# A change to a kernel

A Trainium2 kernel in raw Bass. Each change is traced through the code before it is run; then its result is given, and at the end why.

## The inputs

From the reference program:

~~~python
kernel_name = 'mk_gnn_resnorm_d2_gnn_r32_d7b6f4'
~~~

The reference program's inputs, by name, type and shape:

~~~text
x: float32 [3125, 64]
src: int32 [100000]
dst: int32 [100000]
edge_attr_16: float32 [100000, 16]
L0_gnn_W_att: float32 [64, 16]
L0_gnn_W_i: float32 [64, 64]
L0_gnn_b_i: float32 [64]
L0_gnn_W_j: float32 [64, 64]
L0_gnn_b_j: float32 [64]
L0_gnn_W_v: float32 [64, 64]
L0_gnn_b_v: float32 [64]
L0_gnn_res_dense_W: float32 [3, 64, 64]
L0_gnn_res_dense_b: float32 [3, 64]
L0_gnn_res_res_W: float32 [3, 64, 64]
L0_gnn_res_res_b: float32 [3, 64]
L0_gnn_gate: float32 [64]
L1_gnn_l1_wq: float32 [64, 128]
L1_gnn_l1_bq: float32 [128]
L1_gnn_l1_wk: float32 [64, 128]
L1_gnn_l1_bk: float32 [128]
L1_gnn_l1_wv: float32 [64, 128]
L1_gnn_l1_bv: float32 [128]
L1_gnn_l1_ws: float32 [64, 64]
L1_gnn_l1_bs: float32 [64]
L1_gnn_l2_wq: float32 [64, 128]
L1_gnn_l2_bq: float32 [128]
L1_gnn_l2_wk: float32 [64, 128]
L1_gnn_l2_bk: float32 [128]
L1_gnn_l2_wv: float32 [64, 128]
L1_gnn_l2_bv: float32 [128]
L1_gnn_l2_ws: float32 [64, 64]
L1_gnn_l2_bs: float32 [64]
~~~

## The kernel

This version passes the check below. Parts that the changes do not touch are left out, as marked.

~~~python
from contextlib import ExitStack
import concourse.bass as bass
from concourse import mybir
N = 3125
E = 100000
F = 64
R = 16
P = 125
NT = N // P
G = 8
EP = 128
EJ = -(-E // (EP * 2 * G)) * 2 * G
NG = EJ // G
SHORT = E // EP
LONGS = E - EP * SHORT
TAILG = SHORT // G
assert SHORT + 1 <= EJ and TAILG == NG - 1 and LONGS % 16 == 0
HALF = (NT + 1) // 2
HC = HALF * P
LC = HC // 5
CH = 7
LOADS = 2 * 7 + 2
BLK = 4
MW = 112
D = BLK * MW
ND = CH * D
ON = ND // MW
QN = 5
QUINTS = NT // QN
SLOTS = 28
# ... lines 31 to 44 left out
GAP_SCALE = 4.09
GAP_BIAS = -97.2
POOLED = [k for k in range(1, CH * NT // 5) if k % 5 in (0, 2, 4)]
STEEPED = [k for k in range(CH * NT // 5) if k not in POOLED]
assert SLOTS == NT + LEAD and EARLY + 7 == JPP == NT - 4 and NT + JLEAD == EARLY
# ... lines 50 to 55 stand in the diff
NF = len(FETCHED)
KB = 112
HI = 5
LO = N // HI
LOW = LO + 7
# ... lines 61 to 68 stand in the diff
FLOOR = -1e20
HEADS = 2
EXP_LN_SET = 6
ATT = CH * NT
def build(nc, x, src, dst, edge_attr, W_att, W_i, b_i, W_j, b_j, W_v, b_v, rd_W, rd_b, rr_W, rr_b, gate,
          wq1, bq1, wk1, bk1, wv1, bv1, ws1, bs1, wq2, bq2, wk2, bk2, wv2, bv2, ws2, bs2, out):
    f32 = mybir.dt.float32
    f16 = mybir.dt.float16
# ... lines 77 to 82 left out
    xj_dram = nc.dram_tensor("xj_rows", [N, F], f32, kind="Internal").ap()
    cnt_dram = nc.dram_tensor("edge_counts", [128 * FILLS * FILL, 1], f32, kind="Internal").ap()
    key_dram = nc.dram_tensor("tile_keys", [EJ, EP], f32, kind="Internal").ap()
    target_dram = nc.dram_tensor("fetch_targets", [NG, NF * 5 * EP], f16, kind="Internal").ap()
    cnt_fills = cnt_dram.rearrange("(p a b) o -> p a (b o)", p=128, a=FILLS)
    cnt_rows = cnt_dram[0:N * ND, :].rearrange("(t p d) o -> p t (d o)", p=P, t=NT)
    ctx = ExitStack()
    with ctx:
# ... lines 91 to 94 left out
        def sem(name):
            if name not in sems:
                sems[name] = ctx.enter_context(nc.semaphore(name))
            return sems[name]
        T = sb("scores", SLOTS * HEADS * D)
# ... lines 100 to 102 left out
        hTt = sb("h_features", ND)
# ... lines 104 to 112 left out
        ident = sb("identity", 128)
        small = sb("small", 224)
        halfc = sb("half_column", 1)
        PS = ctx.enter_context(nc.psum_tensor("PS", [128, 8, 512], f32))
# ... lines 117 to 121 left out
        BD = grid(SKt, 9, 0, 128)
        BDraw = grid(T, 9, 0, 128)
        xT2 = CL[:, 4600:4600 + HC]
        M = kTt[:, 0:HC]
        Z = qTt[:, 0:HC]
        LG = Vt[:, 0:HC]
        XA = hTt[:, 0:HC]
        XJ = T[:, 1200:1200 + HC]
# ... lines 130 to 138 left out
        def taken16(n, dt):
            return taken((n + 1) // 2).bitcast(dt)
        gx = [X1t[:, u * G * F:(u + 1) * G * F] for u in range(2)]
        f8 = [taken(G * R), taken(G * R)]
        fT = taken(EP)
        Wblk = taken(G * F)
        low = hTt[:, HC:HC + (2 * ROUND - 1) * EP]
        low_pairs = taken((2 * ROUND - 1) * EP // 2)
        lowh = PS[:, 5, :].bitcast(bf16)[:, 0:(2 * ROUND - 1) * EP]
# ... lines 148 to 154 stand in the diff
        key_rows = [taken(G * EP) for _ in range(2)]
        key_turned = grid(Rt, EJ // KB, 0, EP, KB)
        o = take(R)
        Watt = T[0:F, o:o + R]
        o = take(F)
        WattT = T[0:R, o:o + F]
        iota_i = taken(LOW).bitcast(i32)
        iota_h = taken16(LOW, f16)
        msg, left = (Ht[:, u * G * F:(u + 1) * G * F] for u in range(2))
        pieces = taken16(PIECES * G * F, bf16).rearrange("p (i c) -> p i c", i=PIECES)
        onehot = taken16(G * LOW, bf16).rearrange("p (s c) -> p s c", s=G)
        spread = taken16(G * PIECES * HI * F, bf16).rearrange("p (s i h f) -> p s i h f", s=G, i=PIECES, h=HI)
        last_fifth = spread[:, :, :, HI - 1, :]
        src_i = taken(EJ).bitcast(i32)
        dst_o = take(EJ)
        dst_i = T[:, dst_o:dst_o + EJ].bitcast(i32)
        hi_all, lo_all, key_all, trash_all = (taken(EJ) for _ in range(4))
        at[0] = max(at[0], 11600)
        cnt_all = taken(EJ)
        cidx_all = taken(EJ).bitcast(i32)
        assert at[0] <= SLOTS * HEADS * D, at[0]
        srcf_all, dstf_all = cnt_all, trash_all
# ... lines 177 to 181 left out
        moved, weight, los, keyc = (col(G) for _ in range(4))
        hi_is = col(HI * G).rearrange("p (k s) -> p k s", k=HI)
        hi_k = col(HI * G).rearrange("p (k s) -> p k s", k=HI)
# ... lines 185 to 189 left out
        hi_now = col(NF * HI)
        lane_i = col(1).bitcast(i32)
        lane = col(1)
        rest = XJ[0:P, 0:NT * F].rearrange("p (h c f) -> p c h f", h=HI, c=5)
        rows_f32 = XJn[:, 0:NT, :].rearrange("p (h c) f -> p c h f", c=5)
        third = PIECES * HI * F // 2
# ... lines 196 to 203 stand in the diff
        RM, MB = (t[0:P, :].rearrange("p (h d) -> p h d", h=HEADS) for t in (Rt, MBt))
        RP = PS[0:P, 6:8, 0:D]
        C5 = [CL[0:P, r * QN * D:(r + 1) * QN * D].rearrange("p (t d) -> p t d", t=QN) for r in range(CBUFS)]
        qT, kT = qTt[:, :], kTt[:, :]
        V = Vt[0:P, :].rearrange("p (t h c) -> p t h c", t=NT, h=HEADS)
# ... lines 209 to 255 left out
        AO, DEN = PS[:, 4, 0:D], PS[:, 5, 0:D]
# ... lines 257 to 268 left out
        def load_features(eng, g, u):
            for q, width, rows in edge_parts(edge_attr):
                v = rows.rearrange("(p j) r -> p (j r)", p=q.stop - q.start)
                n = G * R
                if isinstance(g, int) and g == TAILG:
                    n = (width - g * G) * R
                eng.dma_start(f8[u][q, 0:n], v[:, bass.ds(g * (G * R), n)]).then_inc(sem(f"f_loaded{u}"), 16)
        def load_keys(eng, g, u):
            eng.dma_start(key_rows[u].rearrange("p (o c) -> p o c", o=1),
                          key_dram.rearrange("(g s) e -> g (s e)", s=G)[bass.ds(g, 1), :].unsqueeze(0).to_broadcast([EP, 1, G * EP])
                          ).then_inc(sem(f"keys_loaded{u}"), 16)
        def load_targets(eng, g, u):
            eng.dma_start(target_rows[u].rearrange("p (o c) -> p o c", o=1),
                          target_dram[bass.ds(g, 1), :].unsqueeze(0).to_broadcast([P, 1, NF * 5 * EP])).then_inc(sem(f"targets_loaded{u}"), 16)
        def load_weights(eng, h):
            eng.wait_ge(sem("bd_zeroed"), 1)
            q = slice(64 * h, 64 * h + 64)
            for i, w in enumerate((W_i, W_j, W_v)):
# ... lines 287 to 289 left out
            for i, b in enumerate((b_i, b_j, b_v, gate)):
# ... lines 291 to 295 left out
        def _(sp):
            xv = x.rearrange("(t p) f -> p t f", p=P)
            for q in (slice(0, SPLIT), slice(SPLIT, P)):
                sp.dma_start(X[q, :, 0, :], xv[q, 0:HALF, :]).then_inc(sem("x_loaded"), 16)
                sp.dma_start(X[q, 0:NT - HALF, 1, :], xv[q, HALF:NT, :]).then_inc(sem("x_loaded"), 16)
            load_weights(sp, 0)
            sp.wait_ge(sem("edges_padded"), 2)
            for a, dest in ((src, src_i), (dst, dst_i)):
                for q, width, keys in edge_parts(a):
                    sp.dma_start(dest[q, 0:width], keys.rearrange("(p j) -> p j", p=q.stop - q.start)
                                 ).then_inc(sem("edges_loaded"), 16)
            sp.dma_start(Watt, W_att).then_inc(sem("watt_loaded"), 16)
            for u in range(2):
# ... lines 309 to 314 stand in the diff
            for l, (wq, bq, wk, bk, wv, bv, ws, bs) in enumerate(layers):
                for w, dest in ((wq, wq_(l)), (wk, wk_(l)), (wv, wv_(l)), (ws, ws_(l))):
                    sp.dma_start(dest, w).then_inc(sem("layer_weights"), 16)
                for b, i in ((bq, 12 + l), (bk, 14 + l)):
                    sp.dma_start(BC[:, i:i + 1], b.rearrange("(f o) -> f o", o=1)).then_inc(sem("layer_weights"), 16)
                sp.dma_start(BR[:, 128 * l:128 * l + 128], bv.rearrange("(o f) -> o f", o=1).to_broadcast([128, 128])).then_inc(sem("layer_weights"), 16)
            sp.dma_start(BC[F:128, 16:17], layers[0][7].rearrange("(f o) -> f o", o=1)).then_inc(sem("layer_weights"), 16)
            sp.dma_start(BR[:, 256:320], layers[1][7].rearrange("(o f) -> o f", o=1).to_broadcast([128, F])).then_inc(sem("layer_weights"), 16)
            sp.wait_ge(sem("count_added"), 16 * EJ)
            def load(k):
                c, g = k // QUINTS % CH, k % QUINTS
                if k == CBUFS - 1:
                    sp.wait_ge(sem("y_ready"), 5)
                if CBUFS <= k < CH * QUINTS + CBUFS:
                    sp.wait_ge(sem("gaps_stored"), 32 * (k - CBUFS + 1))
                if k >= CBUFS:
                    sp.wait_ge(sem("scored"), QN * (k - CBUFS + 1))
                for q in (slice(0, SPLIT), slice(SPLIT, P)):
                    sp.dma_start(C5[k % CBUFS][q], cnt_rows[q, g * QN:(g + 1) * QN, c * D:(c + 1) * D]).then_inc(sem(f"count_loaded{k % CBUFS}"), 16)
            def store(k):
                c, g = k // QUINTS, k % QUINTS
                if k in POOLED:
                    sp.wait_ge(sem("gap_taken"), POOLED.index(k) + 1)
                else:
                    sp.wait_ge(sem("steepened"), STEEPED.index(k) + 1)
                for q in (slice(0, SPLIT), slice(SPLIT, P)):
                    sp.dma_start(cnt_rows[q, g * QN:(g + 1) * QN, c * D:(c + 1) * D], C5[k % CBUFS][q]).then_inc(sem("gaps_stored"), 16)
            sp.wait_ge(sem("sum_blocks"), 1)
# ... lines 343 to 346 left out
            sp.wait_ge(sem("result_ready"), 1)
            full = N // MW
            sp.dma_start(out[0:full * MW, :].rearrange("(t p) f -> p t f", p=MW), O[:, 0:full, :]).then_inc(sem("stored"), 16)
            sp.dma_start(out[full * MW:N, :], O[0:N - full * MW, full, :]).then_inc(sem("stored"), 16)
            sp.wait_ge(sem("stored"), 32)
        @block.gpsimd
        def _(pool):
            nc.gpsimd.memset(BDraw, 0.0).then_inc(sem("bd_zeroed"), 1)
            nc.gpsimd.iota(src_i[:, SHORT:EJ], pattern=[[0, EJ - SHORT]], base=N, channel_multiplier=0).then_inc(sem("edges_padded"), 1)
            nc.gpsimd.memset(T[:, dst_o + SHORT:dst_o + EJ], 0.0).then_inc(sem("edges_padded"), 1)
            nc.gpsimd.memset(ident[:, :], 0.0).then_inc(sem("ident_zeroed"), 1)
# ... lines 358 to 360 left out
            nc.gpsimd.memset(Wblk, 0.0).then_inc(sem("wblk_zeroed"), 1)
            nc.gpsimd.memset(cfill, EMPTY).then_inc(sem("fills_set"), 1)
            nc.gpsimd.iota(iota_i, pattern=[[1, LOW]], base=0, channel_multiplier=0).then_inc(sem("iota_set"), 1)
            nc.gpsimd.memset(low, float(EARLIER)).then_inc(sem("low_set"), 1)
            pool.wait_ge(sem("low_set"), 1)
            nc.gpsimd.affine_select(out=low, in_=low, compare_op=ALU.is_gt, fill=1.0, base=(ROUND - 1) * EP,
                                    pattern=[[-1, (2 * ROUND - 1) * EP]], channel_multiplier=1).then_inc(sem("low_ready"), 1)
            nc.gpsimd.iota(trash_i, pattern=[[EP, ROUND]], base=N * ND, channel_multiplier=1).then_inc(sem("trash_iota"), 1)
# ... lines 369 to 401 left out
            pool.wait_ge(sem("indexed"), 2 * NG)
# ... lines 403 to 405 left out
            def normalize(g):
                pool.wait_ge(sem("sums_out"), 2 * (g + 1))
                pool.wait_ge(sem("sums_inverted"), 2 * (g + 1))
                nc.gpsimd.tensor_tensor(AOn, AOn, DN, ALU.mult).then_inc(sem("normalized"), 1)
# ... lines 410 to 416 left out
            for g in range(2 * CH):
# ... lines 418 to 432 left out
                if g == JOIN - 1:
                    normalize(g)
                    for b in range(7):
# ... lines 436 to 438 left out
                        nc.gpsimd.tensor_tensor(v, v, BR[0:P, 128:256].unsqueeze(1).to_broadcast([P, n, 128]), ALU.add).then_inc(sem("v_biased"), 1)
            normalize(LAST)
        @block.scalar
        def _(act):
            ssp_n, lin_n = [0], [0]
            def load_exp_ln():
                act.add_instruction(mybir.InstLoadActFuncSet(name=nc.get_next_instruction_name(), engine=mybir.EngineType.Activation, act_func_set_id=EXP_LN_SET, ins=[], outs=[]))
            load_exp_ln()
            load_weights(act, 1)
            def ssp(z):
                k = ssp_n[0]
                ssp_n[0] += 1
                act.wait_ge(sem("ssp_done"), k)
                nc.scalar.activation(LG, z, ACT.Abs).then_inc(sem("ssp_abs"), 1)
                act.wait_ge(sem("ssp_abs"), k + 1)
                nc.scalar.activation(LG, LG, ACT.Exp, scale=-1.0).then_inc(sem("ssp_exp"), 1)
                act.wait_ge(sem("ssp_exp"), k + 1)
                nc.scalar.activation(LG, LG, ACT.Ln, scale=0.5, bias=halfc[:, :]).then_inc(sem("ssp_ln"), 1)
            def lin_bias(b):
                lin_n[0] += 1
                act.wait_ge(sem("lin_done"), lin_n[0])
                act.wait_ge(sem("ssp_done"), ssp_n[0])
                nc.scalar.activation(five(Z), lin5, ACT.Identity, bias=BC[:, b:b + 1]).then_inc(sem("lin_used"), 1)
                act.wait_ge(sem("lin_used"), lin_n[0])
            act.wait_ge(sem("x_blocks"), 1)
            nc.scalar.activation(xT2[:, 0:1500].rearrange("p (a b) -> p a b", a=3), pairs[0], ACT.Copy).then_inc(sem("xT_copied"), 1)
            nc.scalar.activation(xT2[:, 1500:HC].rearrange("p (a b) -> p a b", a=1), pairs[1], ACT.Copy).then_inc(sem("xT_copied"), 1)
            act.wait_ge(sem("xT_copied"), 2)
            act.wait_ge(sem("half_set"), 1)
            ssp(xT2)
            act.wait_ge(sem("bd_in_psum"), 1)
            nc.scalar.activation(BD[:, 0:8, :].rearrange("p (a b) c -> p a (b c)", a=2), PS[:, 4:6, :], ACT.Copy).then_inc(sem("bd_ready"), 1)
            nc.scalar.activation(BD[:, 8, :], PS[:, 6, 0:128], ACT.Copy).then_inc(sem("bd_ready"), 1)
            act.wait_ge(sem("watt_in_psum"), 1)
            nc.scalar.activation(WattT, PS[0:R, 7, 0:F], ACT.Copy).then_inc(sem("wattT_copied"), 1)
            lin_bias(1)
            ssp(Z)
            act.wait_ge(sem("xj_in_psum"), 1)
            for h in range(2):
                nc.scalar.activation(XJn[:, HALF * h:HALF * h + 12, :].rearrange("p (a b) f -> p a b f", a=3),
                                     PS[0:P, 0:3, :].rearrange("p a (b h f) -> p a b h f", h=2, f=F)[:, :, :, h, :],
# ... lines 480 to 509 stand in the diff
                act.wait_ge(sem("left1"), g + 1)
                nc.scalar.activation(pieces[:, 1, :], left, ACT.Copy).then_inc(sem("piece2"), 1)
                act.wait_ge(sem("piece3"), g + 1)
                for s in range(G):
                    if s == 2 and not last:
                        copy_fT(g + 1)
                    if not isinstance(g, int) or g:
                        act.wait_ge(sem("tile_summed"), G * (g - 1) + s + 1)
                    nc.scalar.activation(last_fifth[:, s], pieces[:, :, s * F:(s + 1) * F], ACT.Copy, scale=hi_is[:, VHI, s:s + 1]
                                         ).then_inc(sem("last_fifth_spread"), 1)
            def load_edges(g, u):
                act.wait_ge(sem("matched"), G * (g - 1))
# ... lines 522 to 532 stand in the diff
                load_edges(u + 2, u)
                load_features(act, u + 3, 1 - u)
            with act.Fori(1, NG // 2 - 2) as k:
                for u in range(2):
                    edge_group(2 * k + u, False)
                    load_edges(2 * k + u + 2, u)
                    load_features(act, 2 * k + u + 3, 1 - u)
            for u in range(4):
                edge_group(NG - 4 + u, u == 3)
                if u < 2:
                    load_edges(NG - 2 + u, u)
                if u == 0:
                    load_features(act, NG - 1, 1)
            for k in range(4):
                for a in range(5):
                    n = 5 * k + a
                    if k < 3:
                        act.wait_ge(sem("block_biased"), n + 1)
                        nc.scalar.activation(cols(LG, a), cols(Z, a), ACT.Abs).then_inc(sem("block_abs"), 1)
                    else:
                        act.wait_ge(sem("residual_added"), 10 + a + 1)
                        nc.scalar.activation(cols(LG, a), cols(M, a), ACT.Abs).then_inc(sem("block_abs"), 1)
# ... lines 555 to 559 left out
            for h in range(2):
                nc.scalar.activation(H[:, HALF * h:HALF * h + 12, :].rearrange("p (a b) f -> p a b f", a=3),
                                     PS[0:P, 0:3, :].rearrange("p a (b h f) -> p a b h f", h=2, f=F)[:, :, :, h, :],
                                     ACT.Copy).then_inc(sem("y_nodes"), 1)
            nc.scalar.activation(H[:, 12, :], PS[0:P, 3, 0:F], ACT.Copy).then_inc(sem("y_nodes"), 1)
# ... lines 565 to 590 left out
            def copy_v(b):
                n = min(4, NT - 4 * b)
                act.wait_ge(sem("v_in_psum"), 7 + b + 1)
                nc.scalar.activation(V[:, 4 * b:4 * b + n].rearrange("p t h c -> p t (h c)"),
                                     PS[0:P, 4 + b % 2, 0:n * 128].rearrange("p (t c) -> p t c", t=n), ACT.Copy).then_inc(sem("v_copied"), 1)
            def spread(g):
                act.wait_ge(sem("max_in_psum"), g + 1)
                nc.scalar.activation(MB, PS[0:P, 6:8, 0:D], ACT.Copy).then_inc(sem("max_spread"), 1)
# ... lines 599 to 602 left out
            def copy_sums(g):
# ... lines 604 to 606 left out
                nc.scalar.activation(AOn, AO, ACT.Copy).then_inc(sem("sums_out"), 1)
            def copy_spread(g):
                act.wait_ge(sem("sums_spread"), g + 1)
                nc.scalar.activation(DN, DEN, ACT.Copy).then_inc(sem("spread_copied"), 1)
# ... lines 611 to 613 left out
            def begin_max(g):
                act.wait_ge(sem("scored"), g * NT + 1)
                act.wait_ge(sem("max_spread"), g)
                nc.scalar.activation(RP, Ts[:, g * NT % SLOTS], ACT.Copy).then_inc(sem("max_begun"), 1)
# ... lines 618 to 666 left out
        def _(dve):
            ssp_n, lin_n = [0], [0]
            def ssp(z, dest):
                ssp_n[0] += 1
                dve.wait_ge(sem("ssp_ln"), ssp_n[0])
                nc.vector.scalar_tensor_tensor(dest, z, 0.0, LG, ALU.max, ALU.add).then_inc(sem("ssp_done"), 1)
            chain = [0]
            def link(ins):
                chain[0] += 1
                ins.then_inc(sem("vector_chain"), 1)
                dve.wait_ge(sem("vector_chain"), chain[0])
# ... lines 678 to 681 left out
            for k in range(HI):
                nc.vector.memset(hi_k[:, k, :], float(k)).then_inc(sem("hi_numbers"), 1)
            dve.wait_ge(sem("trash_iota"), 1)
            link(nc.vector.tensor_copy(trash, trash_i))
            dve.wait_ge(sem("iota_set"), 1)
# ... lines 687 to 716 stand in the diff
                if not first:
                    dve.wait_ge(sem("count_added"), 16 * G * (h - 1))
                nc.vector.tensor_copy(cidx[u], cidx_all[:, bass.ds(h * G, G)]).then_inc(sem("counts_staged"), 1)
                nc.vector.tensor_copy(cnt[u], cnt_all[:, bass.ds(h * G, G)]).then_inc(sem("counts_staged"), 1)
            def stage_keys(g):
                nc.vector.tensor_copy(keyc, key_all[:, bass.ds(g * G, G)]).then_inc(sem("key_columns"), 1)
            def match(g, s, u):
# ... lines 724 to 726 left out
                nc.vector.scalar_tensor_tensor(ranked[:, s % 2, :], key_rows[u][:, r * ROUND * EP:(r + 1) * ROUND * EP], keyc[:, s:s + 1],
                                               lowh[:, EP * (ROUND - 1 - e):EP * (2 * ROUND - 1 - e)], ALU.is_equal, ALU.mult,
                                               accum_out=weight[:, s:s + 1]).then_inc(sem("matched"), 1)
            def await_keys(g, u, k):
                dve.wait_ge(sem("key_columns"), g + 1)
                dve.wait_ge(sem(f"keys_loaded{u}"), 16 * (k + 1))
            def index_counts(g):
                sl = bass.ds(g * G, G)
                dve.wait_ge(sem("matched"), G * (g + 1))
# ... lines 736 to 742 stand in the diff
                    dve.wait_ge(sem("rows_in_psum"), NF * g)
                nc.vector.tensor_scalar(target_oh[:, 5 * f:5 * f + 5, :].rearrange("p c e -> p (c e)"),
                                        target_rows[u][:, f * 5 * EP:(f + 1) * 5 * EP], lane[0:P], None, ALU.is_equal
                                        ).then_inc(sem("target_matched"), 1)
            def stage_his(g):
                if not isinstance(g, int) or g:
                    dve.wait_ge(sem("rows_taken"), NF * HI * g)
                nc.vector.tensor_copy(hi_now, hi_matches[:, bass.ds(g * (NF * HI), NF * HI)]).then_inc(sem("hi_staged"), 1)
            def take_fifth(g, f, k, u):
                b = FETCHED[f]
                to = gx[u][:, b * F:(b + 1) * F]
                part = rows_out[:, k * F:(k + 1) * F]
                his = hi_now[:, f * HI + k:f * HI + k + 1]
                if k == 0:
                    dve.wait_ge(sem("hi_staged"), g + 1)
                    dve.wait_ge(sem("rows_in_psum"), NF * g + f + 1)
                    nc.vector.tensor_scalar(to, part, his, None, ALU.mult).then_inc(sem("rows_taken"), 1)
                else:
                    dve.wait_ge(sem("rows_taken"), HI * (NF * g + f) + k)
                    nc.vector.scalar_tensor_tensor(to, part, his, to, ALU.mult, ALU.add).then_inc(sem("rows_taken"), 1)
            def match_low(g, s, first):
                if not first:
                    dve.wait_ge(sem("tile_summed"), G * (g - 1) + s + 1)
                nc.vector.tensor_scalar(onehot[:, s, :], iota_h, los[:, s:s + 1], None, ALU.is_equal).then_inc(sem("low_matched"), 1)
            def compute(g, u, k, first, counts, last, end):
                sl = bass.ds(g * G, G)
                if not isinstance(g, int) or g:
                    dve.wait_ge(sem("last_fifth_spread"), G * g)
                nc.vector.tensor_copy(los, lo_all[:, sl]).then_inc(sem("rows_staged"), 1)
                nc.vector.tensor_tensor(hi_is, hi_all[:, sl].unsqueeze(1).to_broadcast([EP, HI, G]), hi_k, ALU.is_equal
                                        ).then_inc(sem("rows_staged"), 1)
                dve.wait_ge(sem(f"gathered{u}"), 16 * (G - NF) * (k + 1))
                dve.wait_ge(sem("rows_taken"), NF * HI * (g + 1))
                dve.wait_ge(sem("g_in_psum"), g + 1)
                nc.vector.tensor_tensor(msg, gx[u], PS[:, 6, :], ALU.mult).then_inc(sem("messages"), 1)
# ... lines 778 to 793 left out
                for s in range(G):
                    if s >= 4:
                        match_low(g, s, first)
                    for h in range(HI):
                        if h < VHI:
                            nc.vector.tensor_scalar(spread[:, s, :, h, :], pieces[:, :, s * F:(s + 1) * F], hi_is[:, h, s:s + 1], None, ALU.mult
# ... lines 800 to 806 left out
                    match(g + 1, s, 1 - u)
                    if s in (0, 2):
                        match_target(g + 1, s // 2, 1 - u, k + u)
                    if s == 2:
                        stage_his(g + 1)
# ... lines 812 to 848 stand in the diff
                    take_fifth(0, f, h, 0)
            def edge_group(g, u, k, first=False, counts=None, last=False, end=False):
                if not end:
                    stage_keys(g + 1)
                compute(g, u, k, first, counts, last, end)
            for g in range(BEHIND):
                edge_group(g, g % 2, g // 2, g == 0, None if g < BEHIND - 2 else g == BEHIND - 2)
            with dve.Fori(BEHIND // 2, NG // 2 - 1) as k:
                for u in range(2):
                    edge_group(2 * k + u, u, k, counts=False)
            for u in range(2):
                edge_group(NG - 2 + u, u, NG // 2 - 1, last=True, end=u == 1)
            dve.wait_ge(sem("tile_summed"), G * NG)
            nc.vector.memset(AGG[:, HALF - 1, 1, :], 0.0).then_inc(sem("pad_zeroed"), 1)
            copies = 0
            for b in range(HI):
                for h in range(2):
                    his = [k for k in range(HI) if (HI * k + b >= HALF) == h]
                    j = HI * his[0] + b - HALF * h
                    nc.vector.tensor_copy(AGG[:, j:j + HI * (len(his) - 1) + 1:HI, h, :], sums[b][:, his[0]:his[-1] + 1, :]
# ... lines 869 to 874 left out
            nc.vector.tensor_tensor(M[:, 0:1500].rearrange("p (a b) -> p a b", a=3), M[:, 0:1500].rearrange("p (a b) -> p a b", a=3),
                                    pairs[0], ALU.add).then_inc(sem("m_part"), 1)
            nc.vector.tensor_tensor(M[:, 1500:HC], M[:, 1500:HC], PS[:, 3, 0:P], ALU.add).then_inc(sem("m_part"), 1)
            dve.wait_ge(sem("m_part"), 2)
            dve.sem_inc(sem("m_updated"), 1)
            for k in range(3):
# ... lines 881 to 884 left out
                for a in range(5):
                    dve.wait_ge(sem("block_ln"), 5 * k + a + 1)
                    nc.vector.scalar_tensor_tensor(cols(XA, a), cols(Z, a), 0.0, cols(LG, a), ALU.max, ALU.add).then_inc(sem("block_ssp"), 1)
# ... lines 888 to 891 left out
            for a in range(5):
                dve.wait_ge(sem("block_ln"), 15 + a + 1)
                nc.vector.scalar_tensor_tensor(cols(XA, a), cols(M, a), 0.0, cols(LG, a), ALU.max, ALU.add).then_inc(sem("block_ssp"), 1)
# ... lines 895 to 902 left out
            def layernorm(k, rows, total, squares, var, dest):
# ... lines 904 to 909 left out
                nc.vector.tensor_scalar(var, var, 1.0 / F, 1e-5, ALU.mult, ALU.add).then_inc(sem("ln_var"), 1)
# ... lines 911 to 915 left out
            nc.vector.memset(hTt[0:F, N:ND], 0.0).then_inc(sem("hT_cleared"), 1)
            dve.wait_ge(sem("layer_weights"), 16 * LOADS)
            nc.vector.tensor_scalar(BC[:, 12:14], BC[:, 12:14], 0.125, None, ALU.mult).then_inc(sem("bias_scaled"), 1)
# ... lines 919 to 921 left out
            for h in range(HEADS):
                q = slice(F * h, F * h + F)
                nc.vector.tensor_scalar(halves[q, :], ident[q, q], 0.5, None, ALU.mult).then_inc(sem("patterns_set"), 1)
# ... lines 925 to 978 left out
            def outputs(c):
                dve.wait_ge(sem("projected"), CH + c + 1)
                nc.vector.tensor_tensor(O[:, BLK * c:BLK * c + BLK, :], PS[0:MW, part_bank, 0:BLK * F].rearrange("p (t f) -> p t f", t=BLK),
                                        BR[0:MW, 256:320].unsqueeze(1).to_broadcast([MW, BLK, F]), ALU.add).then_inc(sem("attended"), 1)
# ... lines 983 to 990 left out
            for g in range(2 * CH + 1):
                if g == JOIN:
# ... lines 993 to 1003 left out
                    nc.vector.tensor_copy(WL[0:F, 384:448], ident[0:F, 0:F]).then_inc(sem("skip_set"), 1)
# ... lines 1005 to 1025 left out
        def _(pe):
            lin_n = [0]
            def lin(w, v):
                pe.wait_ge(sem("lin_used"), lin_n[0])
                lin_n[0] += 1
                for a in range(5):
                    ins = nc.tensor.matmul(PS[:, a, 0:LC], BD[:, w, :], v[:, a * LC:(a + 1) * LC], start=True, stop=True)
                ins.then_inc(sem("lin_done"), 1)
# ... lines 1034 to 1036 left out
            def to_features(a, name):
                for j in range(HALF):
                    ins = nc.tensor.transpose(block_at[j], a[:, j, :, :].rearrange("p h f -> p (h f)"), ident[0:P, 0:P])
                ins.then_inc(sem(name), 1)
            def to_nodes(a, name):
                for j in range(HALF):
                    ins = nc.tensor.transpose(node_at[j], a[:, j * P:(j + 1) * P], ident[:, :])
                ins.then_inc(sem(name), 1)
            to_features(X, "x_blocks")
            pe.wait_ge(sem("weights_loaded"), 16 * 22)
            for i in range(9):
                ins = nc.tensor.transpose(PS[:, 4 + i // 4, (i % 4) * 128:(i % 4 + 1) * 128], BDraw[:, i, :], ident[:, :])
            ins.then_inc(sem("bd_in_psum"), 1)
            pe.wait_ge(sem("watt_loaded"), 16)
            nc.tensor.transpose(PS[0:R, 7, 0:F], Watt, ident[0:F, 0:F]).then_inc(sem("watt_in_psum"), 1)
# ... lines 1052 to 1073 stand in the diff
                pe.wait_ge(sem("rows_taken"), NF * HI * g)
                nc.tensor.transpose(PS[:, 7, 0:EP], f8[u], ident[:, :]).then_inc(sem("fT_in_psum"), 1)
            def filters(g):
                pe.wait_ge(sem("fT_copied"), g + 1)
                pe.wait_ge(sem("messages"), g)
                nc.tensor.matmul(PS[:, 6, :], fT, Wblk, start=True, stop=True).then_inc(sem("g_in_psum"), 1)
            def fetch_rows(g, f):
                pe.wait_ge(sem("target_matched"), NF * g + f + 1)
                pe.wait_ge(sem("fT_copied"), g + 1)
                pe.wait_ge(sem("rows_taken"), HI * (NF * g + f))
                for c in range(5):
                    for i in range(PIECES):
                        ins = nc.tensor.matmul(rows_out, target_oh[:, 5 * f + c, :], table[c][:, i].rearrange("p h f -> p (h f)"),
                                               start=c == 0 and i == 0, stop=c == 4 and i == PIECES - 1)
                ins.then_inc(sem("rows_in_psum"), 1)
            def sum_tile(g, s, first):
# ... lines 1090 to 1092 left out
                for b in range(HI):
                    for i in range(PIECES):
                        ins = nc.tensor.matmul(PS[:, b, 0:HI * F], onehot[:, s, b * P:b * P + 128], spread[:, s, i].rearrange("p h f -> p (h f)"),
                                               start=first and s == 0 and i == 0, stop=False, skip_group_check=True)
                ins.then_inc(sem("tile_summed"), 1)
            def edge_group(g, u, k, first, last):
                for s in range(G):
                    sum_tile(g, s, first)
                    if last:
                        continue
                    if s == 0:
                        turn_features(g + 1, 1 - u, k + u)
                    if s in (1, 3):
# ... lines 1106 to 1117 stand in the diff
                for u in range(2):
                    edge_group(2 * k + u, u, k, False, False)
            for u in range(2):
                edge_group(NG - 2 + u, u, NG // 2 - 1, False, u == 1)
            pe.wait_ge(sem("sums_ready"), 1)
            to_features(AGG, "sum_blocks")
            pe.wait_ge(sem("m_updated"), 1)
            for k in range(3):
                for a in range(5):
                    if k:
                        pe.wait_ge(sem("residual_added"), 5 * (k - 1) + a + 1)
                    nc.tensor.matmul(product(2 * k, a), BD[:, 3 + k, :], cols(M, a), start=True, stop=True).then_inc(sem("product_done"), 1)
                for a in range(5):
                    pe.wait_ge(sem("block_ssp"), 5 * k + a + 1)
                    nc.tensor.matmul(product(2 * k + 1, a), BD[:, 6 + k, :], cols(XA, a), start=True, stop=True).then_inc(sem("product_done"), 1)
            for a in range(5):
                pe.wait_ge(sem("block_ssp"), 15 + a + 1)
                nc.tensor.matmul(product(6, a), BD[:, 2, :], cols(XA, a), start=True, stop=True).then_inc(sem("product_done"), 1)
            pe.wait_ge(sem("y_ready"), 5)
            to_nodes(Z, "y_in_psum")
            pe.wait_ge(sem("layer_weights"), 16 * LOADS)
            pe.wait_ge(sem("h_ready"), 1)
            for b in range(7):
                n = min(4, NT - 4 * b)
                for t in range(n):
                    ins = nc.tensor.transpose(PS[0:F, b, t * P:(t + 1) * P], X1[:, 4 * b + t, :], ident[0:P, 0:P])
                ins.then_inc(sem("h_block"), 1)
            pe.wait_ge(sem("hT_copied"), 7)
            pe.wait_ge(sem("hT_cleared"), 1)
            for c in range(CH):
                for j, (w, copied) in enumerate(((wk_(0), "k_copied"), (wq_(0), "q_copied"))):
# ... lines 1149 to 1151 left out
            for b in range(7):
                if b >= 2:
                    pe.wait_ge(sem("v_copied"), b - 1)
                for t in range(4 * b, min(4 * b + 4, NT)):
                    ins = nc.tensor.matmul(PS[0:P, 6 + b % 2, t % 4 * 128:(t % 4 + 1) * 128], h_(0, t * P, P), wv_(0), start=True, stop=True)
                ins.then_inc(sem("v_in_psum"), 1)
# ... lines 1158 to 1165 left out
            def next_v(b):
                if b >= 2:
                    pe.wait_ge(sem("v_copied"), 7 + b - 1)
                for t in range(4 * b, min(4 * b + 4, NT)):
                    to = PS[0:P, 4 + b % 2, t % 4 * 128:(t % 4 + 1) * 128]
                    ins = nc.tensor.matmul(to, h_(1, t * P, P), wv_(1), start=True, stop=True)
                ins.then_inc(sem("v_in_psum"), 1)
            def scores(g, i):
# ... lines 1174 to 1180 left out
                for h in range(HEADS):
                    q = slice(F * h, F * h + F)
                    ins = nc.tensor.matmul(score_slot[slot_of(g, i)][:, h, :], kT[q, i * P:(i + 1) * P], qT[q, c * D:(c + 1) * D], start=True, stop=True)
                ins.then_inc(sem("scores_in_psum"), 1)
            def move_max(g):
                pe.wait_ge(sem("max_run"), (g + 1) * (NT - 1))
                for q in range(BLK * HEADS):
                    ins = nc.tensor.transpose(PS[0:MW, 6 + q // BLK, q % BLK * P:(q % BLK + 1) * P], Rt[0:P, q * MW:(q + 1) * MW], ident[0:P, 0:P])
                ins.then_inc(sem("max_moved"), 1)
            def spread_max(g):
                pe.wait_ge(sem("max_ready"), g + 1)
                for q in range(BLK * HEADS):
                    ins = nc.tensor.matmul(PS[0:P, 6 + q // BLK, q % BLK * MW:(q % BLK + 1) * MW], mrow[:, q:q + 1].to_broadcast([MW, P]),
                                           ident[0:MW, 0:MW], start=True, stop=True)
                ins.then_inc(sem("max_in_psum"), 1)
            def weighted(g, i):
# ... lines 1197 to 1207 left out
                for e in range(i - i % 2, i + 1):
                    for h in range(HEADS):
                        q = 2 * (e % 2) + h
                        ins = nc.tensor.matmul(DEN[32 * q:32 * q + 32, :], ones, Ts[:, (n - i + e) % SLOTS, h, :],
# ... lines 1212 to 1216 left out
            def project(g):
# ... lines 1218 to 1224 left out
                for q in range(BLK):
                    to, a = PS[0:MW, part_bank, q * F:(q + 1) * F], c * D + q * MW
                    nc.tensor.matmul(to, AOn[:, q * MW:(q + 1) * MW], halves, start=True, stop=False)
                    ins = nc.tensor.matmul(to, hTt[:, a:a + MW], skip_and_ws, start=False, stop=True)
# ... lines 1229 to 1318 left out
~~~

## The check

Each version is built for the chip and then run in the instruction-level simulator with its race detector on. The run must end, and the outputs must be finite and agree with the reference within bounds. A version can fail by a data race, a semaphore race, a deadlock, NaN or inf, wrong values, a read of memory that it has not written, or a refusal by the build. The simulator fills memory that was never written with NaN and refuses most reads of bytes that still belong to an earlier tile.

## Change 1, to the kernel above

~~~diff
--- before.py
+++ after.py
@@ -50,6 +50,7 @@
 assert ND >= N and D <= 512 and MW <= P
 FILLS = 50
 EARLY_FILLS = 8
+FIRST_FILLS = 3
 ROUND = 4
 FILL = -(-(N * ND + ROUND * EP) // (128 * FILLS))
 FETCHED = (G // 2 - 1, G - 1)
@@ -61,8 +62,6 @@
 PIECES = 3
 VHI = HI - 1
 BEHIND = 4
-KC = N // 2
-KEY0 = KC * (ND + 1)
 EARLIER = 2 * ROUND * EP
 SPLIT = P // 16 * 16
 BIG = 1e30
@@ -148,7 +147,7 @@
         ranked = taken16(2 * ROUND * EP, bf16).rearrange("p (s c) -> p s c", s=2)
         target_oh = taken16(NF * 5 * EP, bf16).rearrange("p (c e) -> p c e", c=NF * 5)[0:P]
         target_rows = [t[0:P, 0:NF * 5 * EP // 2].bitcast(f16) for t in (Rt, MBt)]
-        target_cut = taken16(NF * 5 * EP, f16).rearrange("p (c e) -> p c e", c=NF * 5)[0:NG]
+        target_cut = taken16(NF * 5 * EP, f16).rearrange("p (f c e) -> p f c e", f=NF, c=5)[0:NG]
         target_hi = Vt[:, HC:HC + NF * NG]
         target_lo = Vt[:, HC + NF * NG:HC + 2 * NF * NG]
         hi_matches = Vt[:, HC + 2 * NF * NG:HC + (2 + HI) * NF * NG]
@@ -196,8 +195,9 @@
         table = [t[0:P, HC + third * j:HC + third * j + third].bitcast(bf16).rearrange("p (i h f) -> p i h f", i=PIECES, h=HI)
                  for t, n in ((qTt, 3), (kTt, 2)) for j in range(n)]
         rows_out = PS[:, 7, EP:EP + HI * F]
-        keys_at = [PS[0:KB, j // 4, (j % 4) * EP:(j % 4 + 1) * EP] for j in range(EJ // KB)]
+        keys_at = [PS[0:KB, 5 + j // 4, (j % 4) * EP:(j % 4 + 1) * EP] for j in range(EJ // KB)]
         targets_at = [PS[0:NG, 7, (f + 1) * EP:(f + 2) * EP] for f in range(NF)]
+        both_targets = PS[0:NG, 7, EP:(NF + 1) * EP].rearrange("p (f e) -> p f e", f=NF)
         sums = [PS[0:P, b, 0:HI * F].rearrange("p (h f) -> p h f", h=HI) for b in range(HI)]
         AGG = X
         Ts = T[0:P, :].rearrange("p (s h d) -> p s h d", s=SLOTS, h=HEADS)
@@ -309,6 +309,19 @@
                 load_features(sp, u, u)
             sp.wait_ge(sem("fills_set"), 1)
             for a in range(FILLS):
+                if a == FIRST_FILLS:
+                    sp.wait_ge(sem("wblk_zeroed"), 1)
+                    sp.wait_ge(sem("wattT_copied"), 1)
+                    for j in range(G):
+                        sp.dma_start(Wblk[R * j:R * j + R, F * j:F * j + F], WattT).then_inc(sem("wblk_ready"), 16)
+                    sp.wait_ge(sem("keys_out"), 2)
+                    sp.dma_start(key_dram.rearrange("(j p) e -> p j e", p=KB), key_turned).then_inc(sem("rows_stored"), 16)
+                    sp.wait_ge(sem("targets_cut"), 5)
+                    sp.dma_start(target_dram.rearrange("g (c e) -> g c e", e=EP), target_cut.rearrange("p f c e -> p (f c) e")).then_inc(sem("rows_stored"), 16)
+                    sp.wait_ge(sem("rows_stored"), 32)
+                    for u in range(2):
+                        load_keys(sp, u, u)
+                        load_targets(sp, u, u)
                 if a == EARLY_FILLS:
                     sp.wait_ge(sem("xj_stored"), 32)
                 sp.dma_start(cnt_fills[:, a, :], cfill).then_inc(sem("counts_cleared"), 16)
@@ -480,30 +493,20 @@
                                      ACT.Copy).then_inc(sem("xj_part"), 1)
                 nc.scalar.activation(XJn[:, HALF * h + 12, :], PS[0:P, 3, F * h:F * h + F], ACT.Copy).then_inc(sem("xj_part"), 1)
             act.wait_ge(sem("xj_part"), 4)
-            for c in range(5):
-                nc.scalar.activation(table[c][:, 0], rows_f32[:, c], ACT.Copy).then_inc(sem("table_first"), 1)
             for q in (slice(0, SPLIT), slice(SPLIT, P)):
                 act.dma_start(xj_dram.rearrange("(t p) f -> p t f", p=P)[q], XJn[q, 0:NT, :]).then_inc(sem("xj_stored"), 16)
-            act.wait_ge(sem("wblk_zeroed"), 1)
-            act.wait_ge(sem("wattT_copied"), 1)
-            for j in range(G):
-                act.dma_start(Wblk[R * j:R * j + R, F * j:F * j + F], WattT).then_inc(sem("wblk_ready"), 16)
-            lin_bias(0)
-            ssp(Z)
-            act.wait_ge(sem("keys_turned"), 1)
-            nc.scalar.activation(key_turned[:, 0:4], PS[0:KB, 0, :].rearrange("p (j e) -> p j e", j=4), ACT.Copy).then_inc(sem("keys_out"), 1)
-            nc.scalar.activation(key_turned[:, 4:7], PS[0:KB, 1, 0:3 * EP].rearrange("p (j e) -> p j e", j=3), ACT.Copy).then_inc(sem("keys_out"), 1)
-            act.wait_ge(sem("keys_out"), 2)
-            act.dma_start(key_dram.rearrange("(j p) e -> p j e", p=KB), key_turned).then_inc(sem("rows_stored"), 16)
-            act.wait_ge(sem("targets_cut"), 5 * NF)
-            act.dma_start(target_dram.rearrange("g (c e) -> g c e", e=EP), target_cut).then_inc(sem("rows_stored"), 16)
-            act.wait_ge(sem("table_rest"), 5)
-            for c in range(5):
-                nc.scalar.activation(table[c][:, 1], rest[:, c], ACT.Copy).then_inc(sem("table_second"), 1)
             def copy_fT(g):
                 act.wait_ge(sem("fT_in_psum"), g + 1)
                 act.wait_ge(sem("g_in_psum"), g)
                 nc.scalar.activation(fT, PS[:, 7, 0:EP], ACT.Copy).then_inc(sem("fT_copied"), 1)
+            copy_fT(0)
+            for c in range(5):
+                nc.scalar.activation(table[c][:, 0], rows_f32[:, c], ACT.Copy).then_inc(sem("table_first"), 1)
+            act.wait_ge(sem("table_rest"), 5)
+            for c in range(5):
+                nc.scalar.activation(table[c][:, 1], rest[:, c], ACT.Copy).then_inc(sem("table_second"), 1)
+            lin_bias(0)
+            ssp(Z)
             def edge_group(g, last):
                 act.wait_ge(sem("messages"), g + 1)
                 nc.scalar.activation(pieces[:, 0, :], msg, ACT.Copy).then_inc(sem("piece1"), 1)
@@ -522,11 +525,6 @@
                 load_keys(act, g, u)
                 act.wait_ge(sem("target_matched"), NF * (g - 1))
                 load_targets(act, g, u)
-            act.wait_ge(sem("rows_stored"), 32)
-            for u in range(2):
-                load_keys(act, u, u)
-                load_targets(act, u, u)
-            copy_fT(0)
             load_features(act, 2, 0)
             for u in range(2):
                 edge_group(u, False)
@@ -687,30 +685,36 @@
             nc.vector.tensor_copy(iota_h, iota_i).then_inc(sem("iota_ready"), 1)
             dve.wait_ge(sem("low_ready"), 1)
             nc.vector.tensor_copy(low_pairs.bitcast(bf16), low).then_inc(sem("low16_ready"), 1)
-            def prepare_edges():
+            def prepare_keys():
                 dve.wait_ge(sem("edges_loaded"), 64)
                 nc.vector.tensor_copy(dstf_all, dst_i).then_inc(sem("vector_chain"), 1)
                 chain[0] += 1
                 link(nc.vector.tensor_copy(srcf_all, src_i))
-                nc.vector.scalar_tensor_tensor(key_all, srcf_all, float(ND), dstf_all, ALU.mult, ALU.add).then_inc(sem("vector_chain"), 1)
-                chain[0] += 1
+                nc.vector.scalar_tensor_tensor(key_all, srcf_all, float(ND), dstf_all, ALU.mult, ALU.add).then_inc(sem("keys_ready"), 1)
+            def split_targets():
+                targets = dstf_all[:, FETCHED[0]:EJ:G // NF]
+                link(nc.vector.tensor_scalar(target_hi, targets, float(LO), None, ALU.is_ge))
+                for k in range(2, HI + 1):
+                    link(nc.vector.scalar_tensor_tensor(target_hi, targets, float(k * LO), target_hi, ALU.is_ge, ALU.add))
+                nc.vector.scalar_tensor_tensor(target_lo, target_hi, float(-LO), targets, ALU.mult, ALU.add).then_inc(sem("targets_split"), 1)
+            def turn_out_keys():
+                dve.wait_ge(sem("keys_turned"), 1)
+                nc.vector.tensor_copy(key_turned[:, 0:4], PS[0:KB, 5, :].rearrange("p (j e) -> p j e", j=4)).then_inc(sem("keys_out"), 1)
+                nc.vector.tensor_copy(key_turned[:, 4:7], PS[0:KB, 6, 0:3 * EP].rearrange("p (j e) -> p j e", j=3)).then_inc(sem("keys_out"), 1)
+                dve.wait_ge(sem("targets_turned"), 1)
+                for c in range(5):
+                    nc.vector.tensor_scalar(target_cut[:, :, c, :], both_targets, float(-P * c), None, ALU.add).then_inc(sem("targets_cut"), 1)
+            def prepare_edges():
                 link(nc.vector.tensor_scalar(hi_all, srcf_all, float(LO), None, ALU.is_ge))
                 for k in range(2, HI + 1):
                     link(nc.vector.scalar_tensor_tensor(hi_all, srcf_all, float(k * LO), hi_all, ALU.is_ge, ALU.add))
                 nc.vector.scalar_tensor_tensor(lo_all, hi_all, float(-LO), srcf_all, ALU.mult, ALU.add).then_inc(sem("edges_ready"), 1)
-                for f, b in enumerate(FETCHED):
-                    targets = dstf_all[:, b:EJ:G]
-                    his, los = target_hi[:, f * NG:(f + 1) * NG], target_lo[:, f * NG:(f + 1) * NG]
-                    link(nc.vector.tensor_scalar(his, targets, float(LO), None, ALU.is_ge))
-                    for k in range(2, HI + 1):
-                        link(nc.vector.scalar_tensor_tensor(his, targets, float(k * LO), his, ALU.is_ge, ALU.add))
-                    nc.vector.scalar_tensor_tensor(los, his, float(-LO), targets, ALU.mult, ALU.add).then_inc(sem("targets_split"), 1)
-                    for k in range(HI):
-                        link(nc.vector.tensor_scalar(hi_matches[:, f * HI + k:NG * NF * HI:NF * HI], his, float(k), None, ALU.is_equal))
+                for k in range(HI):
+                    link(nc.vector.tensor_scalar(hi_matches[:, k:NG * NF * HI:HI], target_hi, float(k), None, ALU.is_equal))
+                dve.wait_ge(sem("keys_ready"), 1)
                 for e in range(ROUND):
                     link(nc.vector.tensor_scalar(trash_all[:, e:EJ:ROUND], key_all[:, e:EJ:ROUND], -1.0, trash[:, e:e + 1], ALU.mult, ALU.add))
-                nc.vector.tensor_scalar(key_all, key_all, float(-KEY0), None, ALU.add).then_inc(sem("edges_ready"), 1)
-                dve.wait_ge(sem("edges_ready"), 2)
+                dve.wait_ge(sem("edges_ready"), 1)
             def stage_targets(g, u):
                 nc.vector.tensor_copy(dcur[u], dst_i[:, bass.ds(g * G, G)]).then_inc(sem("targets_staged"), 1)
             def stage_counts(h, u, first):
@@ -736,7 +740,7 @@
                 nc.vector.tensor_copy(cnt_all[:, sl], weight).then_inc(sem("indexed"), 1)
                 nc.vector.scalar_tensor_tensor(moved, weight, float(EARLIER), trash_all[:, sl], ALU.is_ge, ALU.mult).then_inc(sem("moved"), 1)
                 dve.wait_ge(sem("moved"), g + 1)
-                nc.vector.scalar_tensor_tensor(cidx_all[:, sl], key_all[:, sl], float(KEY0), moved, ALU.add, ALU.add).then_inc(sem("indexed"), 1)
+                nc.vector.scalar_tensor_tensor(cidx_all[:, sl], key_all[:, sl], 0.0, moved, ALU.add, ALU.add).then_inc(sem("indexed"), 1)
             def match_target(g, f, u, k):
                 dve.wait_ge(sem(f"targets_loaded{u}"), 16 * (k + 1))
                 if not isinstance(g, int) or g:
@@ -812,37 +816,37 @@
                 if not end:
                     index_counts(g + 1)
             ssp(xT2, XA)
-            prepare_edges()
+            prepare_keys()
+            split_targets()
+            turn_out_keys()
             for u in range(2):
                 stage_targets(u, u)
+            ssp(Z, XJ)
+            prepare_edges()
             stage_keys(0)
-            ssp(Z, XJ)
             dve.wait_ge(sem("lanes_set"), 1)
             nc.vector.tensor_copy(lane, lane_i).then_inc(sem("lanes_ready"), 1)
-            dve.wait_ge(sem("targets_turned"), 1)
-            for f in range(NF):
-                for c in range(5):
-                    nc.vector.tensor_scalar(target_cut[:, 5 * f + c, :], targets_at[f], float(-P * c), None, ALU.add).then_inc(sem("targets_cut"), 1)
             dve.wait_ge(sem("table_first"), 5)
             for c in range(5):
                 nc.vector.tensor_tensor(rest[:, c], rows_f32[:, c], table[c][:, 0], ALU.subtract).then_inc(sem("table_rest"), 1)
-            ssp(Z, M)
+            dve.wait_ge(sem("lanes_ready"), 1)
+            for f in range(NF):
+                match_target(0, f, 0, 0)
             dve.wait_ge(sem("table_second"), 5)
             for c in range(5):
                 nc.vector.tensor_tensor(table[c][:, 2], rest[:, c], table[c][:, 1], ALU.subtract).then_inc(sem("table_third"), 1)
+            dve.wait_ge(sem("iota_ready"), 1)
+            dve.wait_ge(sem("hi_numbers"), HI)
             dve.wait_ge(sem("low16_ready"), 1)
             dve.wait_ge(sem("bd_ready"), 2)
+            dve.wait_ge(sem("keys_out"), 2)
             nc.vector.tensor_copy(PS[:, 5, 0:(2 * ROUND - 1) * EP // 2], low_pairs).then_inc(sem("low_in_psum"), 1)
             dve.wait_ge(sem("low_in_psum"), 1)
-            dve.wait_ge(sem("iota_ready"), 1)
-            dve.wait_ge(sem("hi_numbers"), HI)
-            dve.wait_ge(sem("lanes_ready"), 1)
             await_keys(0, 0, 0)
             for s in range(G):
                 match(0, s, 0)
             index_counts(0)
-            for f in range(NF):
-                match_target(0, f, 0, 0)
+            ssp(Z, M)
             stage_his(0)
             for f in range(NF):
                 for h in range(HI):
@@ -1052,22 +1056,17 @@
             pe.wait_ge(sem("bd_ready"), 2)
             pe.wait_ge(sem("ssp_done"), 1)
             lin(1, XA)
-            pe.wait_ge(sem("ssp_done"), 2)
-            to_nodes(XJ, "xj_in_psum")
-            pe.wait_ge(sem("xj_part"), 4)
-            lin(0, XA)
-            pe.wait_ge(sem("wattT_copied"), 1)
-            pe.wait_ge(sem("targets_split"), NF)
-            for f in range(NF):
-                ins = nc.tensor.transpose(targets_at[f], target_lo[:, f * NG:(f + 1) * NG], ident[:, :])
-            ins.then_inc(sem("targets_turned"), 1)
-            pe.wait_ge(sem("lin_used"), 2)
-            pe.wait_ge(sem("edges_ready"), 2)
+            pe.wait_ge(sem("keys_ready"), 1)
             for j in range(EJ // KB):
                 ins = nc.tensor.transpose(keys_at[j], key_all[:, j * KB:(j + 1) * KB], ident[:, :])
             ins.then_inc(sem("keys_turned"), 1)
-            pe.wait_ge(sem("targets_cut"), 5 * NF)
-            pe.wait_ge(sem("keys_out"), 2)
+            pe.wait_ge(sem("wattT_copied"), 1)
+            pe.wait_ge(sem("targets_split"), 1)
+            for f in range(NF):
+                ins = nc.tensor.transpose(targets_at[f], target_lo[:, f:NF * NG:NF], ident[:, :])
+            ins.then_inc(sem("targets_turned"), 1)
+            pe.wait_ge(sem("ssp_done"), 2)
+            to_nodes(XJ, "xj_in_psum")
             def turn_features(g, u, k):
                 pe.wait_ge(sem(f"f_loaded{u}"), 32 * (k + 1))
                 pe.wait_ge(sem("fT_copied"), g)
@@ -1106,12 +1105,17 @@
                         fetch_rows(g + 1, s // 2)
                     if s == 4:
                         filters(g + 1)
+            pe.wait_ge(sem("targets_cut"), 5)
             turn_features(0, 0, 0)
+            pe.wait_ge(sem("xj_part"), 4)
+            lin(0, XA)
             pe.wait_ge(sem("wblk_ready"), 16 * G)
+            pe.wait_ge(sem("keys_out"), 2)
             filters(0)
             pe.wait_ge(sem("table_third"), 5)
             for f in range(NF):
                 fetch_rows(0, f)
+            pe.wait_ge(sem("lin_used"), 2)
             for u in range(2):
                 edge_group(u, u, 0, u == 0, False)
             with pe.Fori(1, NG // 2 - 1) as k:
~~~

### Trace

1. The diff in order.
   - Constants: `FIRST_FILLS = 3` added; `KC` and `KEY0` dropped.
   - `target_cut` becomes a (f, c, e) view of the same size.
   - `keys_at` moves from PSUM banks 0-1 to 5-6; `both_targets` views bank 7, columns 128-383.
   - SP, at fill 3: takes over the `Wblk` DMAs, the key and target stores, and the first key and target loads.
   - ACT: loses those, `copy_fT(0)` moves up, and `lin_bias(0)`/`ssp(Z)` move after the tables.
   - DVE: `prepare_edges` splits into four functions, keys are no longer centred, DVE evacuates the keys, and `edges_ready` counts to 1.
   - DVE prologue: reordered, with `match_target(0, …)` earlier and `ssp(Z, M)` later.
   - PE: keys and targets are transposed before `to_nodes(XJ)`; `turn_features(0)` precedes `lin(0, XA)`; `lin_used` 2 is awaited before `edge_group`.

2. Sizes: EJ = 784, NG = 98, ND = 3136, KB = 112, so there are 7 key blocks. `FETCHED` = (3, 7) and G // NF = 4.

3. Does the interleaved target layout still index correctly? `dstf_all[:, 3:784:4]` has 196 columns, and column 2g+f is edge column 8g+3+4f. `hi_matches[:, k:980:5]` puts it at (2g+f)*5+k = 10g+5f+k, which `stage_his` and `take_fifth` read (`f * HI + k` within a block of 10). For PE, `target_lo[:, f:196:2]` gives 98 columns, f alone, into `PS[0:98, 7, (f+1)*128…]`. `target_cut[:, :, c, :]` and `both_targets` are both [98, 2, 128]. The store flattens (f c), and `match_target` reads from `f * 5 * EP`. The indexing agrees.

4. Do uncentred keys lose bits? The largest key is 3125*3136 = 9,800,000, below 2^24, so the multiply-add is exact in fp32. PE moves it by transpose, which the Trainium skill's PSUM page says writes the input dtype uncast. DVE copies fp32 to fp32. `key_rows` and `keyc` are both uncentred, so `is_equal` sees the same integers. Index: key + 0.0 + moved, where moved is 0 or trash − key, both exact; formerly KEY0 was added back. Same result.

5. DVE chain in `prepare_keys`. The dst copy increments `vector_chain`, `chain[0] += 1`, and the linked src copy waits for both. `key_all` increments `keys_ready`. `split_targets` links every write of `target_hi`; `target_lo` increments `targets_split`, awaited by PE. `trash_all` aliases `dstf_all`: is it overwritten while still needed? Its writes are in `prepare_edges`, after `targets_turned` has been awaited, which follows `targets_split`, and after `keys_ready`. `cnt_all` aliases `srcf_all`; its last reader increments `edges_ready`, awaited at 1 with one increment per build. `stage_keys(0)` follows `keys_ready`. Ordered.

6. PSUM banks 5-6. ACT reads BD from banks 4-6 and increments `bd_ready` twice; PE waits 2 before `lin(1, XA)`, hence before the seven key transposes. The last transpose increments `keys_turned`; matmul-class instructions complete in order, as the TensorE page states. DVE then reads banks 5 and 6. The next bank 5 writer is the `low_pairs` copy, behind `keys_out` 2. The next bank 6 writer is `filters(0)`, behind `pe.wait_ge(sem("keys_out"), 2)`. Meanwhile `lin(1)` and ACT's bias use banks 0-4. No two engines meet.

7. Bank 7. `watt` is read by ACT, and PE waits `wattT_copied` before the target transposes. DVE reads `both_targets` five times, and PE waits `targets_cut` 5 before `turn_features(0)` writes columns 0-127. ACT reads these; `fetch_rows` waits `fT_copied`. Closed.

8. Banks 0-4. `to_nodes(XJ)` waits `ssp_done` 2; that follows ACT's `lin_used` wait, so bias reads are over. `lin(0)` waits `xj_part` 4. `sum_tile` comes after `lin_used` 2, so ACT has finished reading lin(0). XA in `hTt[:, 0:HC]` is unchanged in the interval shown, since `low` starts at HC.

9. Could the new order deadlock? DVE's `turn_out_keys` waits on PE, whose keys need `bd_ready`, `ssp_done` 1 and `keys_ready`; all precede. The targets need `wattT_copied`, which ACT issues before `lin_bias(1)`. DVE then runs `ssp(Z, XJ)`, needing ACT's second ssp, fed by lin(1). PE turns nodes, ACT copies them, then `copy_fT(0)` waits `fT_in_psum`; PE's turn needs only `targets_cut` 5 and the features. ACT makes table 0, DVE rest, then waits targets 0. SP issues those after `keys_out`, `targets_cut` and `rows_stored` 32, none depending on later ACT work. ACT's second table needs only `table_rest`; then `lin_bias(0)` needs `lin_done` 2, which PE issues before waiting for `wblk_ready`. `ssp(Z, M)` gets `ssp_ln` 3. PE's `fetch_rows(0, f)` needs `target_matched`, `table_third` and `fT_copied`, all reached, and for f = 1 also `rows_taken` 5, from DVE's `take_fifth(0, 0, h)`, which follow `ssp(Z, M)` and need `rows_in_psum` 1 from `fetch_rows(0, 0)`. SP's later wait, `xj_stored` 32 at fill 8, is met by ACT. No cycle shows. An `edges_ready` waiter in an omitted Pool line cannot be checked.

10. Buffer reuse on SP. `key_turned` occupies `Rt[0:112, 0:896]`, and `load_targets(0)` lands in `Rt`. SP waits `rows_stored` 32, the full sum of both stores, so the read of `Rt` is complete. `Wblk` is zeroed (`wblk_zeroed`) and `WattT` copied before the eight DMAs; PE awaits 128 = 16*8.

11. Earlier loads into `key_rows` and earlier writes of `target_oh`: can they meet XJ/`rest` at T 1200-2824? Both come from the same `taken` allocator after `f8`, which SP already fills at the start while BDraw and XJ are pending. The start offset is in an omitted line. `target_cut` was likewise written just before `rest`, without a wait, in the passing order; the bump order places the later takes above it.

12. Semaphores shared by SP and ACT: `keys_loaded0` gets 16 from SP, then 16 from ACT in `load_edges(2, 0)`, after `matched` 8, itself after DVE's wait for 16. `targets_loaded0`: ACT waits `target_matched` 2, after the first wait. Slot 1 likewise uses 16 and 4. A middle trip is unchanged: ACT alone issues.

13. Moved table work. `xj_stored` DMAs now precede `table_first`; both only read `XJn`, and `table_rest` always read `XJn` without being ordered before those DMAs. `rest` overwrites XJ only after `table_first`, which follows `xj_part` and thus PE's read of XJ. `lin_bias(0)` overwrites Z after `ssp_done` 2; Z is `qTt[:, 0:HC]`, and tables begin at HC. `match_target(0)` has `lanes_ready` and `targets_loaded0` awaited; `match(0)` has `low_in_psum`, `key_columns` and `keys_loaded0`.

14. Forecast: no fault survives. The riskiest access is the DVE write of `low_pairs` into bank 5 and `filters(0)` into bank 6, after keys moved there; the two `keys_out` 2 waits close both. Residual doubt lies in omitted waiters and in aliases of T.

Verdict before the run: it passes the check (chance of passing: 80 in 100).

### Result

The version passed the check. It also gave the right result on a Trainium2 chip.

## Why change 1 passed

A near version read memory that it had not written, or went out of bounds:

~~~text
RuntimeError: Attempt to read data for psum tensor PS (id: 1) accessed memory that's partially uninitialized
~~~

From that version to this one:

~~~diff
--- before.py
+++ after.py
@@ -700,6 +700,6 @@
             def turn_out_keys():
                 dve.wait_ge(sem("keys_turned"), 1)
-                nc.vector.tensor_copy(key_turned[:, 0:4], PS[0:KB, 0, :].rearrange("p (j e) -> p j e", j=4)).then_inc(sem("keys_out"), 1)
-                nc.vector.tensor_copy(key_turned[:, 4:7], PS[0:KB, 1, 0:3 * EP].rearrange("p (j e) -> p j e", j=3)).then_inc(sem("keys_out"), 1)
+                nc.vector.tensor_copy(key_turned[:, 0:4], PS[0:KB, 5, :].rearrange("p (j e) -> p j e", j=4)).then_inc(sem("keys_out"), 1)
+                nc.vector.tensor_copy(key_turned[:, 4:7], PS[0:KB, 6, 0:3 * EP].rearrange("p (j e) -> p j e", j=3)).then_inc(sem("keys_out"), 1)
                 dve.wait_ge(sem("targets_turned"), 1)
                 for c in range(5):
~~~

The move of the key transposes is where this could most easily break: the writer's address sits in `keys_at`, the readers' in `turn_out_keys`, and both must name the same banks. PE writes blocks j = 0 to 3 to `PS[0:KB, 5 + j // 4, ...]`, bank 5 columns 0-511, and j = 4 to 6 to bank 6 columns 0-383. After `keys_turned`, DVE reads `PS[0:KB, 5, :]` and `PS[0:KB, 6, 0:3 * EP]`, exactly those columns.

The near version differs only in reading banks 0 and 1. The message reports a partially uninitialized read of `PS`, without naming the instruction. Likely it is the first copy: `lin` fills 325 columns per bank, and the 500-column groups implied by `xT2[:, 0:1500]` with a=3 leave bank 0 columns 500-511 unwritten, while the copy takes 512. The second copy takes only 384 columns. The rule is the checker's, from the message: PSUM read must have been written. On a chip those columns hold old data and the rest is not keys, so wrong keys would follow (not run).

Reuse of the banks is also guarded. `bd_ready` 2 precedes the transposes, `keys_out` 2 precedes both the `low_pairs` copy into bank 5 and `filters(0)` into bank 6. These waits order the engines; the near run does not test the `keys_out` waits.

The trace in hindsight. The forecast was right. Step 6 decided it: seven transposes into banks 5-6, `keys_turned`, DVE's reads there, then `keys_out` 2 before reuse. Recounted: EJ 784, NG 98, largest key 9,800,000, 128 for `wblk_ready`, 32 for `rows_stored`; all agree.

One step is false. Step 11 says `target_cut` was written before `rest` "without a wait"; `dve.wait_ge(sem("table_first"), 5)` stood between them. Its bump-order argument from `target_cut` covers `key_rows` but not `target_oh`, which is taken before `target_cut`; its other argument, from `f8`, which is taken before both, covers `target_oh` too.

Step 11 rested on the left-out start offset of the allocator, and step 9 left a possible unprinted Pool wait on `edges_ready` open. The simulator pass settles both for the checker; the chip's right result agrees.

To carry over. When a transpose's PSUM target is moved to other banks and its evacuation to another engine, check that the evacuation names the same banks and columns, then that the banks' earlier readers and next writers are ordered around it.
